# A change to a kernel

A Trainium2 kernel in raw Bass. Each change is traced through the code before it is run; then its result is given, and at the end why.

## The inputs

The reference program's inputs, by name, type and shape:

~~~text
L0_attn_x: float32 [2, 1024, 128]
L0_attn_W_attn: float32 [128, 384]
L0_attn_b_attn: float32 [384]
L0_attn_W_proj: float32 [128, 128]
L0_attn_b_proj: float32 [128]
L0_ffn_Wqkv: float32 [6, 128, 3072]
L0_ffn_q_scale: float32 [6, 64]
L0_ffn_k_scale: float32 [6, 64]
L0_ffn_Wo: float32 [6, 1024, 128]
L0_ffn_ln_g: float32 [6, 128]
L0_ffn_ln_b: float32 [6, 128]
L0_ffn_W1: float32 [6, 128, 682]
L0_ffn_b1: float32 [6, 682]
L0_ffn_W2: float32 [6, 341, 128]
L0_ffn_b2: float32 [6, 128]
~~~

## The kernel

This version passes the check below. Parts that the changes do not touch are left out, as marked.

~~~python
import concourse.bass as bass
from concourse import mybir
from contextlib import ExitStack
B, N, C, P = 2, 1024, 128, 128
TILES = B * N // P
PER_SEQ = N // P
DEPTH, HEADS, WIN = 6, 16, 32
D = 64
DA = C // HEADS
INNER = HEADS * D
FF = int(C * 4 * 2 / 3)
KEYS = WIN + P
HALF = P // 2
SPAN = HALF + WIN
FF_CHUNKS = [(0, 128), (128, 128), (256, FF - 256)]
CHUNKS = HEADS // 2
ROWS = 32
PER_ROW = ROWS // DA
SUPER = 4
SUPERS = TILES // SUPER
HB = 8 * D
PAR = 9
EPS = 1e-5
QK_AT, V_AT = [0, 1, 2, 4], [3, 5]
COLUMN = [0, INNER, HB, 2 * INNER, INNER + HB, 2 * INNER + HB]
def build(nc, x, Wa, ba, Wp, bp, Wqkv, Wo, scales, W1, W2, par, rope, ident, identb, mask, select, out):
    f32, f32r, bf16 = mybir.dt.float32, mybir.dt.float32r, mybir.dt.bfloat16
    ALU, ACT, AX = mybir.AluOpType, mybir.ActivationFunctionType, mybir.AxisListType
    ctx = ExitStack()
    with ctx:
        def sb(name, shape, dt=f32):
            return ctx.enter_context(nc.sbuf_tensor(name, shape, dt))
        def sem(name):
            return ctx.enter_context(nc.semaphore(name))
# ... lines 35 to 48 left out
        idf = sb("idf", [P, P])
        idb = sb("idb", [P, P], mybir.dt.uint16)
        sel = sb("sel", [P, PER_ROW])
        bias_c = sb("bias_c", [P, 3])
        bias_q = sb("bias_q", [P, 1])
        msk = sb("msk", [P, TILES, SPAN], mybir.dt.uint16)
        vspace = sb("vspace", [P, 4 * INNER])
        vw = vspace[0:SPAN, :].rearrange("p (r h c) -> p r h c", r=2, h=2)
        at = [0]
        def first_only(columns):
            at[0] += columns
            return vspace[:, at[0] - columns:at[0]]
        wa = first_only(3 * C)
        bias_p = first_only(C)
# ... lines 63 to 65 left out
        prob1 = first_only(8 * SPAN).rearrange("p (h k) -> p h k", h=8)
        pT1 = first_only(8 * P)[0:SPAN, :].rearrange("p (h q) -> p h q", h=8)
# ... lines 68 to 86 left out
        v_nat = sb("v_nat", [P, 2, INNER])
        nmax = sb("nmax", [P, 2, HEADS])
        prob = sb("prob", [P, 8, SPAN])
        lsum = sb("lsum", [P, 2, HEADS])
        linv = sb("linv", [P, 2, HEADS])
        pT = sb("pT", [SPAN, 8, P])
        o_nat = sb("o_nat", [P, 2, HB])
        oT = sb("oT", [P, 2, HB])
        used = 2 * 3 * SUPER * P
# ... lines 96 to 103 left out
        veps = sb("veps", [P, TILES])
        rstd = sb("rstd", [P, TILES])
        bank = [ctx.enter_context(nc.psum_tensor(f"bank{i}", [P, 512], f32)) for i in range(8)]
        PJ, SB, OB, YB = bank[0:2], bank[2:4], bank[5], bank[7]
        RING = {4: bank[4], 6: bank[6]}
        S1, QKV = (bank[2:4], bank[0:2]), bank[7]
        PROB1, PT1 = (prob[:, :, :], prob1), (pT[:, :, :], pT1)
        phase = sem("phase")
        x_in = [sem(f"x_in{s}") for s in range(SUPERS)]
        c_loaded = sem("c_loaded")
# ... lines 114 to 116 left out
        init_done = sem("init_done")
# ... lines 118 to 132 left out
        tp_full, tp_free, prev_ready = sem("tp_full"), sem("tp_free"), sem("prev_ready")
        s_ready, max_ready, p_ready = sem("s_ready"), sem("max_ready"), sem("p_ready")
        pt_full, pt_evac, pv_done = sem("pt_full"), sem("pt_evac"), sem("pv_done")
        v_seen = [sem("v_seen0"), sem("v_seen1")]
        v_prev = [sem("v_prev0"), sem("v_prev1")]
        linv_ready, o_evac = sem("linv_ready"), sem("o_evac")
        ot_full, ot_evac = sem("ot_full"), sem("ot_evac")
        wo_done, y_free = sem("wo_done"), sem("y_free")
        f_x, f_t1, f_st, f_eps, f_pow, f_xn, f_t2, f_xnT = (sem(n) for n in (
            "f_x", "f_t1", "f_st", "f_eps", "f_pow", "f_xn", "f_t2", "f_xnT"))
        f_gate, f_act, f_up, f_hid, f_down, f_out = (sem(n) for n in (
            "f_gate", "f_act", "f_up", "f_hid", "f_down", "f_out"))
        out_ready, out_stored = sem("out_ready"), sem("out_stored")
        CONSTS = 16 * 9
        def at_least(eng, s, value):
            if not (isinstance(value, int) and value <= 0):
                eng.wait_ge(s, value)
        def begin(eng, k):
            at_least(eng, phase, 4 * k)
        def end(eng):
            eng.drain().then_inc(phase, 1)
        T1, T2, GATE, UP, DOWN = bank[0:2], bank[6], (bank[2], bank[4]), (bank[3], bank[5]), bank[7]
        def tiles(eng, tile, close, base):
            tile(base, 0, 0, True, False)
            tile(base + 1, 1, 1, False, False)
            with eng.Fori(1, TILES // 2 - 1) as i:
                tile(base + i * 2, i * 2, 0, False, False)
                tile(base + i * 2 + 1, i * 2 + 1, 1, False, False)
            tile(base + TILES - 2, TILES - 2, 0, False, False)
            tile(base + TILES - 1, TILES - 1, 1, False, True)
            close(base + TILES - 1, TILES - 1, 1)
        def layers(eng, layer):
# ... lines 165 to 167 left out
            layer(DEPTH - 1, True)
        def seen(t, p):
            return t * 16 + (32 if p == 0 else 16)
        def prev_in(t, p):
            return t * 8 + (0 if p == 0 else 8)
        block = ctx.enter_context(nc.Block())
        @block.sync
        def _(eng):
            for s in range(SUPERS):
                eng.dma_start(x_nat[:, s * SUPER:(s + 1) * SUPER, :],
                              x[s * SUPER * P:(s + 1) * SUPER * P, :].rearrange("(t p) c -> p t c", p=P)
                              ).then_inc(x_in[s], 16)
            for dst, src in ((idf[:, :], ident), (idb[:, :], identb), (wa, Wa), (wp, Wp),
                             (bias_c[:, :], ba), (bias_p, bp), (msk[:, :, :], mask),
                             (rope0[:, :, :, :], rope), (sel[:, :], select)):
                eng.dma_start(dst, src).then_inc(c_loaded, 16)
            def move_first(t, p, last=False):
                eng.wait_ge(a_v, t + 1)
                at_least(eng, a_pv, t * 2 - 2)
                eng.dma_start(vw1[WIN:SPAN, p, 0, :], v_nat[0:HALF, p, 0:C]).then_inc(a_seen[p], 16)
                eng.dma_start(vw1[:, p, 1, :], v_nat[WIN:P, p, 0:C]).then_inc(a_seen[p], 16)
                if not last:
                    at_least(eng, a_pv, t * 2)
                    eng.dma_start(vw1[0:WIN, 1 - p, 0, :], v_nat[P - WIN:P, p, 0:C]).then_inc(a_before[1 - p], 16)
            def move_values(t, p, last=False):
                eng.wait_ge(pj_act, t * 6 + 6)
                at_least(eng, pv_done, t * 2 - 2)
                eng.dma_start(vw[WIN:SPAN, p, 0, :], v_nat[0:HALF, p, :]).then_inc(v_seen[p], 16)
                eng.dma_start(vw[:, p, 1, :], v_nat[WIN:P, p, :]).then_inc(v_seen[p], 16)
                if not last:
                    at_least(eng, pv_done, t * 2)
                    eng.dma_start(vw[0:WIN, 1 - p, 0, :], v_nat[P - WIN:P, p, :]).then_inc(v_prev[1 - p], 16)
            for l in range(DEPTH):
                t0 = l * TILES
                if l == 0:
                    eng.dma_start(scl[:, :, :], scales[l, :, :, :]).then_inc(scl_loaded, 16)
                    eng.dma_start(wqkv0, Wqkv[l, :, :]).then_inc(qkv_loaded, 16)
                    eng.dma_start(wo[:, :, :], Wo[l, :, :].rearrange("(i p) c -> p i c", p=P)).then_inc(wo_loaded, 16)
                    eng.dma_start(w1[:, :], W1[l, :, :]).then_inc(ffn_loaded, 16)
                    eng.dma_start(w2[:, :, :], W2[l, :, :].rearrange("(i p) c -> p i c", p=P)).then_inc(ffn_loaded, 16)
                    eng.dma_start(vec[:, :], par[l, :, :]).then_inc(ffn_loaded, 16)
                    move_first(0, 0)
                    move_first(1, 1)
# ... lines 211 to 241 left out
        def _(eng):
            def pow_norm(k, g):
                eng.wait_ge(n_eps, k * SUPERS + g + 1)
                nc.gpsimd.tensor_tensor(rstd[:, g * SUPER:(g + 1) * SUPER], veps[:, g * SUPER:(g + 1) * SUPER],
                                        half_neg[:, 0:SUPER], ALU.pow).then_inc(n_pow, 1)
# ... lines 247 to 309 left out
            for k in (1, 2):
                for g in range(SUPERS):
                    pow_norm(k, g)
            nc.gpsimd.memset(vw[0:WIN, 0, 0, :], 0.0).then_inc(init_done, 1)
            eng.wait_ge(init_done, 10)
            end(eng)
            begin(eng, 3)
            rotate(0)
            def layer(l, last):
                with eng.Fori(1, TILES) as n:
                    rotate((n + l * TILES) * 4)
                for s in range(SUPERS):
                    F = l * SUPERS + s
# ... lines 323 to 337 left out
        def _(eng):
            def lnT(k):
                for s in range(SUPERS):
                    K = k * SUPERS + s
# ... lines 342 to 352 left out
            def copy_input(n, p):
                lo = C // 2
                nc.scalar.activation(xs[0:lo, p, :], xA[0:lo, n, 1:P + 1], ACT.Copy).then_inc(xs_ready, 1)
                nc.scalar.activation(xs[lo:C, p, :], xA[lo:C, n, 0:P], ACT.Copy).then_inc(xs_ready, 1)
# ... lines 357 to 391 left out
            def heads_out_first(t):
                eng.wait_ge(a_ot_full, t + 1)
                at_least(eng, a_wo, t)
                nc.scalar.activation(oT[:, 0, 0:P], RING[4][:, 0:P], ACT.Identity, bias=bias_c[:, 2:3]).then_inc(a_ot_evac, 1)
            def exps(t, p, G, b):
                eng.wait_ge(max_ready, t * 4 + (2 * G + b + 1))
                at_least(eng, pt_full, t * 4 + (2 * G + b - 1))
                for i in range(4):
                    head = 8 * G + 2 * i + b
                    last = nc.scalar.activation(
                        prob[:, 4 * b + i, :], SB[b][:, i * SPAN:(i + 1) * SPAN], ACT.Exp,
                        bias=nmax[:, p, 8 * G + 4 * b + i:8 * G + 4 * b + i + 1], accum_out=lsum[:, p, head:head + 1])
                last.then_inc(p_ready, 1)
            def probs_out(t, G, b, at):
                eng.wait_ge(pt_full, t * 4 + (2 * G + b + 1))
                at_least(eng, pv_done, t * 2 + G)
                nc.scalar.activation(pT[:, 4 * b:4 * b + 4, :], RING[at][0:SPAN, :].rearrange("p (h q) -> p h q", h=4),
                                     ACT.Copy).then_inc(pt_evac, 1)
            def square(t, j, fresh=False):
                eng.wait_ge(pj_ready, t * 6 + (QK_AT[j] + 1))
                if not (fresh and j < 2):
                    at_least(eng, n2_ready, t * 4 + (j - 1))
                nc.scalar.activation(sq[:, j % 2, :], PJ[QK_AT[j] % 2][:, :], ACT.Square).then_inc(pj_act, 1)
            def values(t, p, j):
                eng.wait_ge(pj_ready, t * 6 + (V_AT[j] + 1))
                at_least(eng, v_seen[p], seen(t, p) - 32)
                at_least(eng, v_prev[1 - p], t * 8 - (0 if p == 0 else 8))
                nc.scalar.activation(v_nat[:, p, j * HB:(j + 1) * HB], PJ[V_AT[j] % 2][:, :], ACT.Copy).then_inc(pj_act, 1)
            def heads_out_T(t, G, at):
                eng.wait_ge(ot_full, t * 2 + (G + 1))
                at_least(eng, wo_done, t * 2 + (G - 1))
                nc.scalar.activation(oT[:, G, :], RING[at][:, :], ACT.Copy).then_inc(ot_evac, 1)
            def heads_T(t, p, j, at):
                eng.wait_ge(tp_full, t * 4 + (j + 1))
                at_least(eng, s_ready, t * 2 - 2)
                src = RING[at][:, :].rearrange("p (g q) -> p g q", g=4)
                g0 = 4 * (j // 2)
                dst = qT[:, p, g0:g0 + 4, :] if j % 2 == 0 else kT[:, p, g0:g0 + 4, WIN:KEYS]
                nc.scalar.activation(dst, src, ACT.Copy).then_inc(tp_free, 1)
# ... lines 431 to 476 left out
            def layer(l, last):
                t0 = l * TILES
                def tile(t, n, p, opening, closing):
                    if closing:
                        shifted(l, 0)
                        shifted(l, 1)
                    exps(t, p, 0, 0)
                    if not closing:
                        square(t + 1, 0)
                    heads_T(t, p, 2, 6 if opening else 4)
                    if not opening:
                        heads_out_T(t - 1, 1, 6)
                    exps(t, p, 0, 1)
                    if not closing:
                        square(t + 1, 1)
                    heads_T(t, p, 3, 4)
                    if not closing and not (isinstance(n, int) and n == TILES - 2):
                        copy_input(n + 2, p)
                    probs_out(t, 0, 0, 6)
                    if not closing:
                        square(t + 1, 2)
                    probs_out(t, 0, 1, 4)
                    exps(t, p, 1, 0)
                    exps(t, p, 1, 1)
                    if closing:
                        normed_T(0)
                    else:
                        values(t + 1, 1 - p, 0)
                        heads_T(t + 1, 1 - p, 0, 6)
                    probs_out(t, 1, 0, 4)
                    if closing:
                        normed_T(1)
                    else:
                        square(t + 1, 3)
                        values(t + 1, 1 - p, 1)
                        heads_T(t + 1, 1 - p, 1, 6)
                    probs_out(t, 1, 1, 6)
                    heads_out_T(t, 0, 4)
                def normed_T(s):
                    F = l * SUPERS + s
                    if s == 0:
                        eng.wait_ge(ffn_loaded, (l + 1) * 48)
                    eng.wait_ge(f_t2, F + 1)
                    if s >= 2:
                        eng.wait_ge(f_up, (F - 1) * 3)
                    nc.scalar.activation(xnT[:, s % 2, :], T2[:, :], ACT.Identity, scale=vec[:, 0:1],
                                         bias=vec[:, 1:2]).then_inc(f_xnT, 1)
                def gate(s, i):
                    m = FF_CHUNKS[i][1]
# ... lines 526 to 568 left out
        def _(eng):
# ... lines 570 to 610 left out
            def residual_first(t, n):
                eng.wait_ge(a_wo, t + 1)
                nc.vector.tensor_tensor(y_nat[:, n, :], RING[6][:, 0:C], bias_p, ALU.add).then_inc(a_y, 1)
            def copy_prev_first(t, n, p):
                at_least(eng, a_k, t)
                at_least(eng, a_keys, t - 1)
                nc.vector.tensor_scalar(kT[:, p, 0, 0:WIN], kT[:, 1 - p, 0, P:KEYS], follows[:, bass.ds(n, 1)], None,
                                        ALU.mult).then_inc(a_prev, 1)
            def maxima(t, p, G):
                for b in range(2):
                    eng.wait_ge(s_ready, t * 2 + (G + 1))
                    nc.vector.tensor_reduce(nmax[:, p, 8 * G + 4 * b:8 * G + 4 * b + 4],
                                            SB[b][:, 0:4 * SPAN].rearrange("p (h k) -> p h k", h=4),
                                            AX.X, ALU.max, negate=True).then_inc(max_ready, 1)
            def heads_out(t, p, G):
                eng.wait_ge(pv_done, t * 2 + (G + 1))
                hs = slice(8 * G, 8 * G + 8)
                nc.vector.reciprocal(linv[:, p, hs], lsum[:, p, hs]).then_inc(linv_ready, 1)
                eng.wait_ge(linv_ready, t * 2 + (G + 1))
                nc.vector.tensor_tensor(
                    o_nat[:, G, :].rearrange("p (h d) -> p h d", d=D), OB[:, :].rearrange("p (h d) -> p h d", d=D),
                    linv[:, p, hs].rearrange("p (h o) -> p h o", o=1).to_broadcast([P, 8, D]),
                    ALU.mult).then_inc(o_evac, 1)
            def residual(t, n):
                eng.wait_ge(wo_done, t * 2 + 2)
                nc.vector.tensor_tensor(xB[:, n + 1, 0:1], YB[:, P - 1:P], xA[:, n, P:P + 1], ALU.add)
                nc.vector.tensor_tensor(xB[:, n, 1:P + 1], YB[:, 0:P], xA[:, n, 1:P + 1], ALU.add
                                        ).then_inc(y_free, 1)
            def copy_prev(t, n, p):
                at_least(eng, tp_free, t * 4)
                at_least(eng, s_ready, t * 2 - 2)
                nc.vector.tensor_scalar(kT[:, p, :, 0:WIN], kT[:, 1 - p, :, P:KEYS], follows[:, bass.ds(n, 1)], None,
                                        ALU.mult).then_inc(prev_ready, 1)
            def input_rest(t, n, p):
                eng.wait_ge(xs_ready, t * 2 + 2)
# ... lines 646 to 746 left out
            def layer(l, last):
                t0 = l * TILES
                def norm_stats(s):
                    F = l * SUPERS + s
# ... lines 751 to 759 left out
                def norm(s):
                    F = l * SUPERS + s
                    eng.wait_ge(f_pow, F + 1)
                    if s:
                        eng.wait_ge(f_t2, F)
                    for j in range(SUPER):
                        last = nc.vector.tensor_scalar(xn[:, j, :], T1[s % 2][:, j * C:(j + 1) * C], mv[:, j, 0:1],
                                                       rstd[:, j:j + 1], ALU.subtract, ALU.mult)
                    last.then_inc(f_xn, 1)
# ... lines 769 to 783 left out
                def tile(t, n, p, opening, closing):
                    maxima(t, p, 0)
                    if closing:
                        norm_stats(0)
                    if not opening:
                        heads_out(t - 1, 1 - p, 1)
                        if not (isinstance(n, int) and n == 1):
                            residual(t - 2, n - 2)
                    if closing:
                        norm(0)
                        norm_stats(1)
                    else:
                        rotary(t + 1, n + 1, 0)
                        rotary(t + 1, n + 1, 1)
                    maxima(t, p, 1)
                    if closing:
                        norm(1)
                    else:
                        rotary(t + 1, n + 1, 2)
                    heads_out(t, p, 0)
                    if not closing:
                        copy_prev(t + 1, n + 1, 1 - p)
                        if not (isinstance(n, int) and n == TILES - 2):
                            input_rest(t + 2, n + 2, p)
                        rotary(t + 1, n + 1, 3)
                def close(t, n, p):
                    eng.wait_ge(y_free, t0 + PER_SEQ)
                    nc.vector.memset(xB[:, PER_SEQ, 0:1], 0.0).then_inc(edge, 1)
                    residual(t - 1, n - 1)
                    heads_out(t, p, 1)
                    residual(t, n)
                tiles(eng, tile, close, t0)
# ... lines 816 to 858 left out
        def _(eng):
# ... lines 860 to 954 left out
            def scores(t, n, p, G):
                eng.wait_ge(tp_free, t * 4 + (2 * G + 2))
                eng.wait_ge(prev_ready, t + 1)
                at_least(eng, p_ready, t * 4 + 2 * G)
                for b in range(2):
                    nc.tensor.matmul(SB[b][:, 0:4 * SPAN], idb[:, :].bitcast(bf16),
                                     msk[:, n, :].bitcast(bf16).rearrange("p (o k) -> p o k", o=1).to_broadcast([P, 4, SPAN]),
                                     start=True, stop=False, skip_group_check=True)
                for i in range(4):
                    g, cols = 4 * G + i, slice(i * SPAN, (i + 1) * SPAN)
                    for half in range(2):
                        qs, ks = slice(half * HALF, (half + 1) * HALF), slice(half * HALF, half * HALF + SPAN)
                        for b in range(2):
                            rows = slice(b * D, (b + 1) * D)
                            last = nc.tensor.matmul(SB[b][qs, cols], qT[rows, p, g, qs], kT[rows, p, g, ks],
                                                    start=False, stop=True, skip_group_check=True)
                last.then_inc(s_ready, 1)
            def transpose_probs(t, G, b, at):
                eng.wait_ge(p_ready, t * 4 + (2 * G + b + 1))
                for i in range(4):
                    last = nc.tensor.transpose(RING[at][0:SPAN, i * P:(i + 1) * P], prob[:, 4 * b + i, :], idf[:, :])
                last.then_inc(pt_full, 1)
            def weigh_values(t, p, G):
                eng.wait_ge(pt_evac, t * 4 + (2 * G + 2))
                at_least(eng, o_evac, t * 2 + G)
                eng.wait_ge(v_seen[p], seen(t, p))
                at_least(eng, v_prev[p], prev_in(t, p))
                for i in range(4):
                    for b in range(2):
                        head, a = 8 * G + 2 * i + b, (2 * i + b) * D
                        for half in range(2):
                            qs = slice(half * HALF, (half + 1) * HALF)
                            last = nc.tensor.matmul(OB[qs, a:a + D], pT[:, 4 * b + i, qs],
                                                    vw[:, p, half, head * D:(head + 1) * D], start=True, stop=True,
                                                    skip_group_check=True)
                last.then_inc(pv_done, 1)
            def project(t, p, x, fresh=False):
                if x == 0:
                    eng.wait_ge(xs_rest, t * 2 + 2)
                if not (fresh and x < 2):
                    at_least(eng, pj_act, t * 6 + (x - 1))
                    if x in (0, 2, 3, 4):
                        at_least(eng, pj_dve, t * 4 + {0: 0, 2: 1, 3: 2, 4: 3}[x])
                hi, rest = w_hi[:, COLUMN[x]:COLUMN[x] + HB], w_lo[:, COLUMN[x]:COLUMN[x] + HB]
                nc.tensor.matmul(PJ[x % 2][:, :], xs[:, p, :], hi, start=True, stop=False)
                nc.tensor.matmul(PJ[x % 2][:, :], xs[:, p, :], rest, start=False, stop=False)
                nc.tensor.matmul(PJ[x % 2][:, :], xs_lo[:, p, :], hi, start=False, stop=True).then_inc(pj_ready, 1)
            def transpose_heads(t, j, at):
                eng.wait_ge(w_ready, t * 4 + (j + 1))
                for i in range(4):
                    last = nc.tensor.transpose(RING[at][:, i * P:(i + 1) * P], w_nat[:, j % 2, i * P:(i + 1) * P], idf[:, :])
                last.then_inc(tp_full, 1)
            def transpose_out(t, G, at):
                eng.wait_ge(o_evac, t * 2 + (G + 1))
                for i in range(4):
                    last = nc.tensor.transpose(RING[at][:, i * P:(i + 1) * P], o_nat[:, G, i * P:(i + 1) * P], idf[:, :])
                last.then_inc(ot_full, 1)
            def project_out(t, G):
                eng.wait_ge(ot_evac, t * 2 + (G + 1))
                if G == 0:
                    at_least(eng, y_free, t)
                for i in range(4):
                    last = nc.tensor.matmul(YB[:, 0:P], wo[:, 4 * G + i, :], oT[:, G, i * P:(i + 1) * P],
                                            start=G == 0 and i == 0, stop=G == 1 and i == 3)
                last.then_inc(wo_done, 1)
# ... lines 1020 to 1048 left out
            def layer(l, last):
                t0 = l * TILES
                def transpose_in(s):
                    F = l * SUPERS + s
# ... lines 1053 to 1056 left out
                def transpose_normed(s):
                    eng.wait_ge(f_xn, l * SUPERS + s + 1)
                    for j in range(SUPER):
                        last = nc.tensor.transpose(T2[:, j * P:(j + 1) * P], xn[:, j, :], idf[:, :])
                    last.then_inc(f_t2, 1)
# ... lines 1062 to 1074 left out
                def down(s):
                    F = l * SUPERS + s
# ... lines 1077 to 1084 left out
                def tile(t, n, p, opening, closing):
# ... lines 1086 to 1094 left out
                    if opening:
                        eng.wait_ge(tp_free, t * 4 + 1)
                    else:
                        eng.wait_ge(ot_evac, t * 2 - 1)
                    transpose_heads(t, 2, 6 if opening else 4)
                    if not opening:
                        eng.wait_ge(pt_evac, t * 4)
                        transpose_out(t - 1, 1, 6)
                        project_out(t - 1, 0)
                    if closing:
                        transpose_in(1)
                    else:
                        project(t + 1, 1 - p, 1)
                    eng.wait_ge(tp_free, t * 4 + (2 if opening else 3))
                    transpose_heads(t, 3, 4)
                    if opening:
                        eng.wait_ge(tp_free, t * 4 + 3)
                    else:
                        eng.wait_ge(ot_evac, t * 2)
                    transpose_probs(t, 0, 0, 6)
                    if not closing:
                        project(t + 1, 1 - p, 2)
                    eng.wait_ge(tp_free, t * 4 + 4)
                    transpose_probs(t, 0, 1, 4)
                    scores(t, n, p, 1)
                    if not closing:
                        project(t + 1, 1 - p, 3)
                    eng.wait_ge(pt_evac, t * 4 + 1)
                    if closing:
                        transpose_normed(0)
                    else:
                        transpose_heads(t + 1, 0, 6)
                    weigh_values(t, p, 0)
                    eng.wait_ge(pt_evac, t * 4 + 2)
                    transpose_probs(t, 1, 0, 4)
                    if not opening:
                        project_out(t - 1, 1)
                    if closing:
                        eng.wait_ge(f_xnT, l * SUPERS + 1)
                        transpose_normed(1)
                    else:
                        project(t + 1, 1 - p, 4)
                        project(t + 1, 1 - p, 5)
                        eng.wait_ge(tp_free, t * 4 + 5)
                        transpose_heads(t + 1, 1, 6)
                    eng.wait_ge(pt_evac, t * 4 + 3)
                    transpose_out(t, 0, 4)
                    if closing:
                        eng.wait_ge(f_xnT, l * SUPERS + 2)
                    else:
                        eng.wait_ge(tp_free, t * 4 + 6)
                    transpose_probs(t, 1, 1, 6)
                def close_layer(t, n, p):
                    gate_up(0, 0)
                    weigh_values(t, p, 1)
                    project_out(t, 0)
                    eng.wait_ge(ot_evac, t * 2 + 1)
                    transpose_out(t, 1, 4)
                    project_out(t, 1)
                eng.wait_ge(wo_loaded, (l + 1) * 16)
                tiles(eng, tile, close_layer, t0)
                for s in range(SUPERS):
# ... lines 1157 to 1181 left out
def _constants():
    import numpy as np
    f = np.float32
    half = np.arange(0, D, 2, dtype=f)
    inv_freq = (f(1.0) / f(10000.0) ** (half / f(D))).astype(f)
    t = np.arange(N, dtype=f)
    freqs = t[:, None] * inv_freq[None, :]
    freqs = np.concatenate([freqs, freqs], -1)
    base = (half + f(0.4 * D)) / f(1.4 * D)
    scale = base[None, :] ** ((t - f(N // 2)) / f(WIN // 2))[:, None]
    scale = np.concatenate([scale, scale], -1).astype(f)
    cos, sin = np.cos(freqs), np.sin(freqs)
    sign = np.concatenate([-np.ones(D // 2, f), np.ones(D // 2, f)])
    inv = f(1.0) / scale
    tabs = np.stack([cos * scale, sin * sign * scale, cos * inv * f(8), sin * sign * inv * f(8)])
    rope = tabs.reshape(4, PER_SEQ, P, D).transpose(2, 0, 1, 3).astype(f)
    i = np.arange(P)[:, None]
    tile = np.arange(TILES)[:, None, None] % PER_SEQ
    key = np.arange(SPAN)[None, :] + np.where(i < HALF, -WIN, WIN)
    seen = (key <= i) & (key >= i - WIN)
    mask = np.where(seen[None] & ((key >= 0)[None] | (tile > 0)), 0.0, -1e30).transpose(1, 0, 2).astype(f)
    eye = np.eye(P, dtype=f)
    def bf16_bits(a):
        return (np.ascontiguousarray(a).view(np.uint32) >> 16).astype(np.uint16)
    return np.ascontiguousarray(rope), eye, bf16_bits(eye), bf16_bits(mask)
def kernel(L0_attn_x, L0_attn_W_attn, L0_attn_b_attn, L0_attn_W_proj, L0_attn_b_proj, L0_ffn_Wqkv, L0_ffn_q_scale,
           L0_ffn_k_scale, L0_ffn_Wo, L0_ffn_ln_g, L0_ffn_ln_b, L0_ffn_W1, L0_ffn_b1, L0_ffn_W2, L0_ffn_b2):
    import numpy as np
    import concourse.bacc as bacc
    from concourse.bass_utils import run_bass_kernel_spmd
    A = np.ascontiguousarray
    rope, eye, eyeb, mask = _constants()
    def swap(s):
        return np.concatenate([s[:, D // 2:], s[:, :D // 2]], -1)
    qs, ks = np.asarray(L0_ffn_q_scale), np.asarray(L0_ffn_k_scale)
    scales = np.stack([qs, swap(qs), ks, swap(ks)], 1)
    scales = A(np.broadcast_to(scales[:, None], (DEPTH, P, 4, D)))
    par = np.zeros((DEPTH, P, PAR), np.float32)
# ... lines 1220 to 1226 left out
    ins = {
        "x": A(np.asarray(L0_attn_x).reshape(B * N, C)), "w_attn": A(L0_attn_W_attn),
        "b_attn": A(np.asarray(L0_attn_b_attn).reshape(3, C).T), "w_proj": A(L0_attn_W_proj),
        "b_proj": A(np.broadcast_to(np.asarray(L0_attn_b_proj), (P, C))), "w_qkv": A(L0_ffn_Wqkv),
        "w_o": A(L0_ffn_Wo), "scales": scales, "w_1": A(L0_ffn_W1), "w_2": w2, "vectors": par, "rope": rope,
        "identity": eye, "identity_bf16": eyeb, "mask": mask, "select": np.tile(np.repeat(np.eye(PER_ROW, dtype=np.float32), DA, 0), (P // ROWS, 1)),
    }
    nc = bacc.Bacc("TRN2", target_bir_lowering=False, num_devices=1)
    aps = [nc.dram_tensor(k, a.shape, mybir.dt.from_np(a.dtype), kind="ExternalInput").ap() for k, a in ins.items()]
    out = nc.dram_tensor("out", (B * N, C), mybir.dt.float32, kind="ExternalOutput").ap()
# ... lines 1237 to 1240 left out
~~~

## The check

Each version is built for the chip and then run in the instruction-level simulator with its race detector on. The run must end, and the outputs must be finite and agree with the reference within bounds. A version can fail by a data race, a semaphore race, a deadlock, NaN or inf, wrong values, a read of memory that it has not written, or a refusal by the build. The simulator fills memory that was never written with NaN and refuses most reads of bytes that still belong to an earlier tile. The race detector takes semaphore waits and drains, with what follows from them, as order. Queue order serves between TensorE's matmuls and transposes, except in the row-tile case below; on another engine it does not order a compute instruction's write after an earlier compute instruction's read, whatever the distance. It also counts as data races, when nothing orders them, two engines on one PSUM bank and 32-partition quadrant, reads included; two matmuls from different row tiles of one tiling mode into one bank and quadrant; and two Pool instructions in which different Q7 cores both read or both write the same 16 partitions, the cores being counted from each operand's start partition. A wait on an engine's compute instruction covers its earlier compute instructions. Most reads of SBUF or PSUM bytes last written under another tensor's name are refused, padding included.

## Change 1, to the kernel above

~~~diff
--- before.py
+++ after.py
@@ -12,6 +12,7 @@
 KEYS = WIN + P
 HALF = P // 2
 SPAN = HALF + WIN
+BLOCKS, SEEN = P // WIN, 2 * WIN
 FF_CHUNKS = [(0, 128), (128, 128), (256, FF - 256)]
 CHUNKS = HEADS // 2
 ROWS = 32
@@ -23,7 +24,7 @@
 EPS = 1e-5
 QK_AT, V_AT = [0, 1, 2, 4], [3, 5]
 COLUMN = [0, INNER, HB, 2 * INNER, INNER + HB, 2 * INNER + HB]
-def build(nc, x, Wa, ba, Wp, bp, Wqkv, Wo, scales, W1, W2, par, rope, ident, identb, mask, select, out):
+def build(nc, x, Wa, ba, Wp, bp, Wqkv, Wo, scales, W1, W2, par, rope, ident, identb, mask, mask_block, select, out):
     f32, f32r, bf16 = mybir.dt.float32, mybir.dt.float32r, mybir.dt.bfloat16
     ALU, ACT, AX = mybir.AluOpType, mybir.ActivationFunctionType, mybir.AxisListType
     ctx = ExitStack()
@@ -52,8 +53,9 @@
         bias_c = sb("bias_c", [P, 3])
         bias_q = sb("bias_q", [P, 1])
         msk = sb("msk", [P, TILES, SPAN], mybir.dt.uint16)
+        mskB = sb("mskB", [P, TILES, SEEN], mybir.dt.uint16)
         vspace = sb("vspace", [P, 4 * INNER])
-        vw = vspace[0:SPAN, :].rearrange("p (r h c) -> p r h c", r=2, h=2)
+        vw = vspace[:, :].rearrange("p (r w c) -> p r w c", r=2, w=BLOCKS)
         at = [0]
         def first_only(columns):
             at[0] += columns
@@ -87,9 +89,10 @@
         v_nat = sb("v_nat", [P, 2, INNER])
         nmax = sb("nmax", [P, 2, HEADS])
         prob = sb("prob", [P, 8, SPAN])
+        probs = prob[:, :, :].rearrange("p h k -> p (h k)")[:, 0:8 * SEEN]
         lsum = sb("lsum", [P, 2, HEADS])
         linv = sb("linv", [P, 2, HEADS])
-        pT = sb("pT", [SPAN, 8, P])
+        pT = sb("pT", [P, 8, P])
         o_nat = sb("o_nat", [P, 2, HB])
         oT = sb("oT", [P, 2, HB])
         used = 2 * 3 * SUPER * P
@@ -104,10 +107,11 @@
         veps = sb("veps", [P, TILES])
         rstd = sb("rstd", [P, TILES])
         bank = [ctx.enter_context(nc.psum_tensor(f"bank{i}", [P, 512], f32)) for i in range(8)]
-        PJ, SB, OB, YB = bank[0:2], bank[2:4], bank[5], bank[7]
+        PJ, SB, YB = bank[0:2], bank[2:4], bank[7]
+        OB, O2 = bank[5], (bank[5][:, 0:HB // 2], bank[7][:, P:P + HB // 2])
         RING = {4: bank[4], 6: bank[6]}
         S1, QKV = (bank[2:4], bank[0:2]), bank[7]
-        PROB1, PT1 = (prob[:, :, :], prob1), (pT[:, :, :], pT1)
+        PROB1, PT1 = (prob[:, :, :], prob1), (pT[0:SPAN, :, :], pT1)
         phase = sem("phase")
         x_in = [sem(f"x_in{s}") for s in range(SUPERS)]
         c_loaded = sem("c_loaded")
@@ -133,6 +137,7 @@
         tp_full, tp_free, prev_ready = sem("tp_full"), sem("tp_free"), sem("prev_ready")
         s_ready, max_ready, p_ready = sem("s_ready"), sem("max_ready"), sem("p_ready")
         pt_full, pt_evac, pv_done = sem("pt_full"), sem("pt_evac"), sem("pv_done")
+        pv_begun = sem("pv_begun")
         v_seen = [sem("v_seen0"), sem("v_seen1")]
         v_prev = [sem("v_prev0"), sem("v_prev1")]
         linv_ready, o_evac = sem("linv_ready"), sem("o_evac")
@@ -143,7 +148,7 @@
         f_gate, f_act, f_up, f_hid, f_down, f_out = (sem(n) for n in (
             "f_gate", "f_act", "f_up", "f_hid", "f_down", "f_out"))
         out_ready, out_stored = sem("out_ready"), sem("out_stored")
-        CONSTS = 16 * 9
+        CONSTS = 16 * 10
         def at_least(eng, s, value):
             if not (isinstance(value, int) and value <= 0):
                 eng.wait_ge(s, value)
@@ -170,6 +175,10 @@
             return t * 16 + (32 if p == 0 else 16)
         def prev_in(t, p):
             return t * 8 + (0 if p == 0 else 8)
+        def seen_block(t, p):
+            return 4 * seen(t, p)
+        def prev_block(t, p):
+            return 2 * prev_in(t, p)
         block = ctx.enter_context(nc.Block())
         @block.sync
         def _(eng):
@@ -178,7 +187,7 @@
                               x[s * SUPER * P:(s + 1) * SUPER * P, :].rearrange("(t p) c -> p t c", p=P)
                               ).then_inc(x_in[s], 16)
             for dst, src in ((idf[:, :], ident), (idb[:, :], identb), (wa, Wa), (wp, Wp),
-                             (bias_c[:, :], ba), (bias_p, bp), (msk[:, :, :], mask),
+                             (bias_c[:, :], ba), (bias_p, bp), (msk[:, :, :], mask), (mskB[:, :, :], mask_block),
                              (rope0[:, :, :, :], rope), (sel[:, :], select)):
                 eng.dma_start(dst, src).then_inc(c_loaded, 16)
             def move_first(t, p, last=False):
@@ -192,11 +201,20 @@
             def move_values(t, p, last=False):
                 eng.wait_ge(pj_act, t * 6 + 6)
                 at_least(eng, pv_done, t * 2 - 2)
-                eng.dma_start(vw[WIN:SPAN, p, 0, :], v_nat[0:HALF, p, :]).then_inc(v_seen[p], 16)
-                eng.dma_start(vw[:, p, 1, :], v_nat[WIN:P, p, :]).then_inc(v_seen[p], 16)
+                for b in range(2):
+                    eng.dma_start(vw[b * SEEN + WIN:(b + 1) * SEEN, p, 0, :].rearrange("p (g c) -> p g c", g=2),
+                                  four_heads(p, b, 0, WIN)).then_inc(v_seen[p], 16)
+                for w in range(1, BLOCKS):
+                    for b in range(2):
+                        eng.dma_start(vw[b * SEEN:(b + 1) * SEEN, p, w, :].rearrange("p (g c) -> p g c", g=2),
+                                      four_heads(p, b, (w - 1) * WIN, SEEN)).then_inc(v_seen[p], 16)
                 if not last:
                     at_least(eng, pv_done, t * 2)
-                    eng.dma_start(vw[0:WIN, 1 - p, 0, :], v_nat[P - WIN:P, p, :]).then_inc(v_prev[1 - p], 16)
+                    for b in range(2):
+                        eng.dma_start(vw[b * SEEN:b * SEEN + WIN, 1 - p, 0, :].rearrange("p (g c) -> p g c", g=2),
+                                      four_heads(p, b, P - WIN, WIN)).then_inc(v_prev[1 - p], 16)
+            def four_heads(p, b, row, rows):
+                return v_nat[row:row + rows, p, :].rearrange("p (g b c) -> p g b c", g=2, b=2)[:, :, b, :]
             for l in range(DEPTH):
                 t0 = l * TILES
                 if l == 0:
@@ -310,7 +328,7 @@
             for k in (1, 2):
                 for g in range(SUPERS):
                     pow_norm(k, g)
-            nc.gpsimd.memset(vw[0:WIN, 0, 0, :], 0.0).then_inc(init_done, 1)
+            nc.gpsimd.memset(vw[:, 0, 0, :], 0.0).then_inc(init_done, 1)
             eng.wait_ge(init_done, 10)
             end(eng)
             begin(eng, 3)
@@ -395,17 +413,19 @@
                 nc.scalar.activation(oT[:, 0, 0:P], RING[4][:, 0:P], ACT.Identity, bias=bias_c[:, 2:3]).then_inc(a_ot_evac, 1)
             def exps(t, p, G, b):
                 eng.wait_ge(max_ready, t * 4 + (2 * G + b + 1))
-                at_least(eng, pt_full, t * 4 + (2 * G + b - 1))
+                at_least(eng, pt_full, t * 2 + G)
                 for i in range(4):
-                    head = 8 * G + 2 * i + b
+                    h = 2 * i + b
+                    slot = 2 * (h % 4) + h // 4
                     last = nc.scalar.activation(
-                        prob[:, 4 * b + i, :], SB[b][:, i * SPAN:(i + 1) * SPAN], ACT.Exp,
-                        bias=nmax[:, p, 8 * G + 4 * b + i:8 * G + 4 * b + i + 1], accum_out=lsum[:, p, head:head + 1])
+                        probs[:, slot * SEEN:(slot + 1) * SEEN], SB[b][:, (4 * G + i) * SEEN:(4 * G + i + 1) * SEEN], ACT.Exp,
+                        bias=nmax[:, p, 8 * G + 4 * b + i:8 * G + 4 * b + i + 1],
+                        accum_out=lsum[:, p, 8 * G + h:8 * G + h + 1])
                 last.then_inc(p_ready, 1)
-            def probs_out(t, G, b, at):
-                eng.wait_ge(pt_full, t * 4 + (2 * G + b + 1))
-                at_least(eng, pv_done, t * 2 + G)
-                nc.scalar.activation(pT[:, 4 * b:4 * b + 4, :], RING[at][0:SPAN, :].rearrange("p (h q) -> p h q", h=4),
+            def probs_out(t, G, at):
+                eng.wait_ge(pt_full, t * 2 + (G + 1))
+                at_least(eng, pv_done, t * 2 + (G - 1))
+                nc.scalar.activation(pT[:, 4 * G:4 * G + 4, :], RING[at][:, :].rearrange("p (h q) -> p h q", h=4),
                                      ACT.Copy).then_inc(pt_evac, 1)
             def square(t, j, fresh=False):
                 eng.wait_ge(pj_ready, t * 6 + (QK_AT[j] + 1))
@@ -414,8 +434,8 @@
                 nc.scalar.activation(sq[:, j % 2, :], PJ[QK_AT[j] % 2][:, :], ACT.Square).then_inc(pj_act, 1)
             def values(t, p, j):
                 eng.wait_ge(pj_ready, t * 6 + (V_AT[j] + 1))
-                at_least(eng, v_seen[p], seen(t, p) - 32)
-                at_least(eng, v_prev[1 - p], t * 8 - (0 if p == 0 else 8))
+                at_least(eng, v_seen[p], seen_block(t, p) - 128)
+                at_least(eng, v_prev[1 - p], t * 16 - (0 if p == 0 else 16))
                 nc.scalar.activation(v_nat[:, p, j * HB:(j + 1) * HB], PJ[V_AT[j] % 2][:, :], ACT.Copy).then_inc(pj_act, 1)
             def heads_out_T(t, G, at):
                 eng.wait_ge(ot_full, t * 2 + (G + 1))
@@ -492,26 +512,24 @@
                     heads_T(t, p, 3, 4)
                     if not closing and not (isinstance(n, int) and n == TILES - 2):
                         copy_input(n + 2, p)
-                    probs_out(t, 0, 0, 6)
                     if not closing:
                         square(t + 1, 2)
-                    probs_out(t, 0, 1, 4)
+                    probs_out(t, 0, 6)
                     exps(t, p, 1, 0)
                     exps(t, p, 1, 1)
                     if closing:
                         normed_T(0)
                     else:
                         values(t + 1, 1 - p, 0)
-                        heads_T(t + 1, 1 - p, 0, 6)
-                    probs_out(t, 1, 0, 4)
+                        heads_T(t + 1, 1 - p, 0, 4)
+                        square(t + 1, 3)
+                    probs_out(t, 1, 4 if closing else 6)
                     if closing:
                         normed_T(1)
                     else:
-                        square(t + 1, 3)
                         values(t + 1, 1 - p, 1)
-                        heads_T(t + 1, 1 - p, 1, 6)
-                    probs_out(t, 1, 1, 6)
-                    heads_out_T(t, 0, 4)
+                        heads_T(t + 1, 1 - p, 1, 4)
+                    heads_out_T(t, 0, 4 if closing else 6)
                 def normed_T(s):
                     F = l * SUPERS + s
                     if s == 0:
@@ -620,17 +638,19 @@
                 for b in range(2):
                     eng.wait_ge(s_ready, t * 2 + (G + 1))
                     nc.vector.tensor_reduce(nmax[:, p, 8 * G + 4 * b:8 * G + 4 * b + 4],
-                                            SB[b][:, 0:4 * SPAN].rearrange("p (h k) -> p h k", h=4),
+                                            SB[b][:, 4 * G * SEEN:4 * (G + 1) * SEEN].rearrange("p (h k) -> p h k", h=4),
                                             AX.X, ALU.max, negate=True).then_inc(max_ready, 1)
             def heads_out(t, p, G):
                 eng.wait_ge(pv_done, t * 2 + (G + 1))
-                hs = slice(8 * G, 8 * G + 8)
-                nc.vector.reciprocal(linv[:, p, hs], lsum[:, p, hs]).then_inc(linv_ready, 1)
+                nc.vector.reciprocal(linv[:, p, 8 * G:8 * G + 8], lsum[:, p, 8 * G:8 * G + 8]).then_inc(linv_ready, 1)
                 eng.wait_ge(linv_ready, t * 2 + (G + 1))
-                nc.vector.tensor_tensor(
-                    o_nat[:, G, :].rearrange("p (h d) -> p h d", d=D), OB[:, :].rearrange("p (h d) -> p h d", d=D),
-                    linv[:, p, hs].rearrange("p (h o) -> p h o", o=1).to_broadcast([P, 8, D]),
-                    ALU.mult).then_inc(o_evac, 1)
+                for b in range(2):
+                    h0 = 8 * G + 4 * b
+                    last = nc.vector.tensor_tensor(
+                        o_nat[:, G, b * HB // 2:(b + 1) * HB // 2].rearrange("p (h d) -> p h d", d=D),
+                        O2[b].rearrange("p (h d) -> p h d", d=D),
+                        linv[:, p, h0:h0 + 4].rearrange("p (h o) -> p h o", o=1).to_broadcast([P, 4, D]), ALU.mult)
+                last.then_inc(o_evac, 1)
             def residual(t, n):
                 eng.wait_ge(wo_done, t * 2 + 2)
                 nc.vector.tensor_tensor(xB[:, n + 1, 0:1], YB[:, P - 1:P], xA[:, n, P:P + 1], ALU.add)
@@ -955,37 +975,39 @@
             def scores(t, n, p, G):
                 eng.wait_ge(tp_free, t * 4 + (2 * G + 2))
                 eng.wait_ge(prev_ready, t + 1)
-                at_least(eng, p_ready, t * 4 + 2 * G)
+                at_least(eng, p_ready, t * 4 + (2 * G - 2))
                 for b in range(2):
-                    nc.tensor.matmul(SB[b][:, 0:4 * SPAN], idb[:, :].bitcast(bf16),
-                                     msk[:, n, :].bitcast(bf16).rearrange("p (o k) -> p o k", o=1).to_broadcast([P, 4, SPAN]),
+                    nc.tensor.matmul(SB[b][:, 4 * G * SEEN:4 * (G + 1) * SEEN], idb[:, :].bitcast(bf16),
+                                     mskB[:, n, :].bitcast(bf16).rearrange("p (o k) -> p o k", o=1).to_broadcast([P, 4, SEEN]),
                                      start=True, stop=False, skip_group_check=True)
                 for i in range(4):
-                    g, cols = 4 * G + i, slice(i * SPAN, (i + 1) * SPAN)
-                    for half in range(2):
-                        qs, ks = slice(half * HALF, (half + 1) * HALF), slice(half * HALF, half * HALF + SPAN)
+                    g, cols = 4 * G + i, slice((4 * G + i) * SEEN, (4 * G + i + 1) * SEEN)
+                    for w in range(BLOCKS):
+                        qs, ks = slice(w * WIN, (w + 1) * WIN), slice(w * WIN, w * WIN + SEEN)
                         for b in range(2):
                             rows = slice(b * D, (b + 1) * D)
                             last = nc.tensor.matmul(SB[b][qs, cols], qT[rows, p, g, qs], kT[rows, p, g, ks],
                                                     start=False, stop=True, skip_group_check=True)
                 last.then_inc(s_ready, 1)
-            def transpose_probs(t, G, b, at):
-                eng.wait_ge(p_ready, t * 4 + (2 * G + b + 1))
+            def transpose_probs(t, G, at):
+                eng.wait_ge(p_ready, t * 4 + (2 * G + 2))
                 for i in range(4):
-                    last = nc.tensor.transpose(RING[at][0:SPAN, i * P:(i + 1) * P], prob[:, 4 * b + i, :], idf[:, :])
+                    last = nc.tensor.transpose(RING[at][:, i * P:(i + 1) * P], probs[:, 2 * i * SEEN:2 * (i + 1) * SEEN],
+                                               idf[:, :])
                 last.then_inc(pt_full, 1)
             def weigh_values(t, p, G):
-                eng.wait_ge(pt_evac, t * 4 + (2 * G + 2))
+                eng.wait_ge(pt_evac, t * 2 + (G + 1))
                 at_least(eng, o_evac, t * 2 + G)
-                eng.wait_ge(v_seen[p], seen(t, p))
-                at_least(eng, v_prev[p], prev_in(t, p))
+                eng.wait_ge(v_seen[p], seen_block(t, p))
+                at_least(eng, v_prev[p], prev_block(t, p))
+                eng.sem_inc(pv_begun, 1)
                 for i in range(4):
-                    for b in range(2):
-                        head, a = 8 * G + 2 * i + b, (2 * i + b) * D
-                        for half in range(2):
-                            qs = slice(half * HALF, (half + 1) * HALF)
-                            last = nc.tensor.matmul(OB[qs, a:a + D], pT[:, 4 * b + i, qs],
-                                                    vw[:, p, half, head * D:(head + 1) * D], start=True, stop=True,
+                    for w in range(BLOCKS):
+                        qs = slice(w * WIN, (w + 1) * WIN)
+                        for b in range(2):
+                            rows = slice(b * SEEN, (b + 1) * SEEN)
+                            last = nc.tensor.matmul(O2[b][qs, i * D:(i + 1) * D], pT[rows, 4 * G + i, qs],
+                                                    vw[rows, p, w, (4 * G + i) * D:(4 * G + i + 1) * D], start=True, stop=True,
                                                     skip_group_check=True)
                 last.then_inc(pv_done, 1)
             def project(t, p, x, fresh=False):
@@ -1095,10 +1117,10 @@
                     if opening:
                         eng.wait_ge(tp_free, t * 4 + 1)
                     else:
-                        eng.wait_ge(ot_evac, t * 2 - 1)
+                        eng.wait_ge(tp_free, t * 4 + 2)
                     transpose_heads(t, 2, 6 if opening else 4)
                     if not opening:
-                        eng.wait_ge(pt_evac, t * 4)
+                        eng.wait_ge(ot_evac, t * 2 - 1)
                         transpose_out(t - 1, 1, 6)
                         project_out(t - 1, 0)
                     if closing:
@@ -1107,26 +1129,28 @@
                         project(t + 1, 1 - p, 1)
                     eng.wait_ge(tp_free, t * 4 + (2 if opening else 3))
                     transpose_heads(t, 3, 4)
+                    if not closing:
+                        project(t + 1, 1 - p, 2)
                     if opening:
                         eng.wait_ge(tp_free, t * 4 + 3)
                     else:
                         eng.wait_ge(ot_evac, t * 2)
-                    transpose_probs(t, 0, 0, 6)
-                    if not closing:
-                        project(t + 1, 1 - p, 2)
-                    eng.wait_ge(tp_free, t * 4 + 4)
-                    transpose_probs(t, 0, 1, 4)
+                    transpose_probs(t, 0, 6)
                     scores(t, n, p, 1)
                     if not closing:
                         project(t + 1, 1 - p, 3)
-                    eng.wait_ge(pt_evac, t * 4 + 1)
                     if closing:
+                        eng.wait_ge(pt_evac, t * 2 + 1)
                         transpose_normed(0)
                     else:
-                        transpose_heads(t + 1, 0, 6)
+                        eng.wait_ge(tp_free, t * 4 + 4)
+                        transpose_heads(t + 1, 0, 4)
                     weigh_values(t, p, 0)
-                    eng.wait_ge(pt_evac, t * 4 + 2)
-                    transpose_probs(t, 1, 0, 4)
+                    if closing:
+                        eng.wait_ge(tp_free, t * 4 + 4)
+                    else:
+                        eng.wait_ge(pt_evac, t * 2 + 1)
+                    transpose_probs(t, 1, 4 if closing else 6)
                     if not opening:
                         project_out(t - 1, 1)
                     if closing:
@@ -1136,14 +1160,9 @@
                         project(t + 1, 1 - p, 4)
                         project(t + 1, 1 - p, 5)
                         eng.wait_ge(tp_free, t * 4 + 5)
-                        transpose_heads(t + 1, 1, 6)
-                    eng.wait_ge(pt_evac, t * 4 + 3)
-                    transpose_out(t, 0, 4)
-                    if closing:
-                        eng.wait_ge(f_xnT, l * SUPERS + 2)
-                    else:
-                        eng.wait_ge(tp_free, t * 4 + 6)
-                    transpose_probs(t, 1, 1, 6)
+                        transpose_heads(t + 1, 1, 4)
+                    eng.wait_ge(pt_evac, t * 2 + 2)
+                    transpose_out(t, 0, 4 if closing else 6)
                 def close_layer(t, n, p):
                     gate_up(0, 0)
                     weigh_values(t, p, 1)
@@ -1200,17 +1219,21 @@
     key = np.arange(SPAN)[None, :] + np.where(i < HALF, -WIN, WIN)
     seen = (key <= i) & (key >= i - WIN)
     mask = np.where(seen[None] & ((key >= 0)[None] | (tile > 0)), 0.0, -1e30).transpose(1, 0, 2).astype(f)
+    row, kk = i % WIN, np.arange(SEEN)[None, :]
+    block = (kk >= row) & (kk <= row + WIN)
+    there = (kk >= WIN) | (i >= WIN)
+    mask_block = np.where(block[None] & (there[None] | (tile > 0)), 0.0, -1e30).transpose(1, 0, 2).astype(f)
     eye = np.eye(P, dtype=f)
     def bf16_bits(a):
         return (np.ascontiguousarray(a).view(np.uint32) >> 16).astype(np.uint16)
-    return np.ascontiguousarray(rope), eye, bf16_bits(eye), bf16_bits(mask)
+    return np.ascontiguousarray(rope), eye, bf16_bits(eye), bf16_bits(mask), bf16_bits(mask_block)
 def kernel(L0_attn_x, L0_attn_W_attn, L0_attn_b_attn, L0_attn_W_proj, L0_attn_b_proj, L0_ffn_Wqkv, L0_ffn_q_scale,
            L0_ffn_k_scale, L0_ffn_Wo, L0_ffn_ln_g, L0_ffn_ln_b, L0_ffn_W1, L0_ffn_b1, L0_ffn_W2, L0_ffn_b2):
     import numpy as np
     import concourse.bacc as bacc
     from concourse.bass_utils import run_bass_kernel_spmd
     A = np.ascontiguousarray
-    rope, eye, eyeb, mask = _constants()
+    rope, eye, eyeb, mask, mask_block = _constants()
     def swap(s):
         return np.concatenate([s[:, D // 2:], s[:, :D // 2]], -1)
     qs, ks = np.asarray(L0_ffn_q_scale), np.asarray(L0_ffn_k_scale)
@@ -1229,7 +1252,7 @@
         "b_attn": A(np.asarray(L0_attn_b_attn).reshape(3, C).T), "w_proj": A(L0_attn_W_proj),
         "b_proj": A(np.broadcast_to(np.asarray(L0_attn_b_proj), (P, C))), "w_qkv": A(L0_ffn_Wqkv),
         "w_o": A(L0_ffn_Wo), "scales": scales, "w_1": A(L0_ffn_W1), "w_2": w2, "vectors": par, "rope": rope,
-        "identity": eye, "identity_bf16": eyeb, "mask": mask, "select": np.tile(np.repeat(np.eye(PER_ROW, dtype=np.float32), DA, 0), (P // ROWS, 1)),
+        "identity": eye, "identity_bf16": eyeb, "mask": mask, "mask_block": mask_block, "select": np.tile(np.repeat(np.eye(PER_ROW, dtype=np.float32), DA, 0), (P // ROWS, 1)),
     }
     nc = bacc.Bacc("TRN2", target_bir_lowering=False, num_devices=1)
     aps = [nc.dram_tensor(k, a.shape, mybir.dt.from_np(a.dtype), kind="ExternalInput").ap() for k, a in ins.items()]
~~~

### Trace

1. Hunks in order.
   - Constants `BLOCKS` = 4 and `SEEN` = 64; new input `mask_block` and new buffer `mskB` [128, 16, 64].
   - `vw` re-cut over all 128 partitions as r=2, w=4, c=512. New view `probs` of 512 columns; `pT` grows to 128 partitions.
   - PSUM: `O2` is `bank[5][:, 0:256]` and `bank[7][:, 128:384]`. `YB` stays `bank[7]`.
   - `pv_begun` added, `CONSTS` becomes 16 * 10, `seen_block` and `prev_block` added.
   - SP: `move_values` issues 8 DMAs per tile to `v_seen`, 2 to `v_prev`.
   - Pool: the memset covers `vw[:, 0, 0, :]`.
   - ACT: `exps`, `probs_out`, `values` counts and tile order.
   - DVE: `maxima` columns; `heads_out` reads both parts of `O2`.
   - PE: `scores`, `transpose_probs`, `weigh_values`, tile order and ring banks.
   - Host: mask building and inputs.

2. Is the constants count right? The DMA list goes from 9 to 10 entries, 16 each, so 160 matches `CONSTS = 16 * 10`. `mskB` is filled by SP under its own name. It adds 16*64*2 = 2048 bytes per partition. `pT` only gains partitions. The total cannot be formed from the printed lines, and the growth is small.

3. `vw` shape: 2*4*512 = 4096 = `4 * INNER`. Block w=0 gets rows b*64+32 up to (b+1)*64 from `v_nat` rows 0..31. Rows b*64 up to b*64+32 come from the previous tile's last 32 rows, or from the memset. Blocks 1..3 read 64 rows from 0, 32 and 64, and the last ends at 128. All rows have a writer under `vspace`. The widened memset covers columns 0:512 of `vspace`, inside the columns the old one covered. It remains in the phase-2 part of Pool's program, before `end(eng)` and `begin(eng, 3)`.

4. DMA counts: each tile makes 2 + 3*2 = 8 increments of 16 = 128 on `v_seen[p]`. `seen_block(0, 0)` = 4*32 = 128; `seen_block(1, 1)` = 4*(16+16) = 128; t=2 gives 256. `v_prev` gets 32 per move: `prev_block(1, 1)` = 32 and `prev_block(2, 0)` = 32. `values(2, 0, j)` waits `v_seen[0]` for 128 and `v_prev[1]` for 32, so tile 0's DMAs have finished reading before `v_nat[:, 0]` is rewritten. These counts agree.

5. Head order: are the right values weighed? In `exps`, h = 2i+b and slot = 2*(h%4)+h//4. For h=5 the slot is 3: columns 192:256, the upper half of pair 1. After the transpose, `pT` rows 64:128 of slot 4G+1 hold head 8G+5. `four_heads` with b=1 puts heads 8G+4..8G+7 into the upper rows, column (4G+1)*64 being head 8G+5. `O2[1]` columns 64:128 then receive it, and `heads_out` uses `linv` at 8G+4+1. The mapping is consistent.

6. Scores banks: both G now live in `SB[b]`, columns G*256. Could `scores(t, 1)` write while ACT reads G=0? Its own `p_ready` wait is only for 4t, but `transpose_probs(t, 0, 6)` stands ahead on PE and waits `p_ready` 4t+2. `maxima` of G=0 precedes those exponentials through `max_ready`. For the next tile, `transpose_probs(t-1, 1, ...)` has waited for `p_ready` 4t. No overlap there. G=1's start clears bits of a G=0 group that is already complete.

7. Row tiles: `scores` and `weigh_values` use rows b*64 with b choosing the bank, so two row tiles of that mode never share a bank and quadrant. Start partitions 0/64 and 0/32/64/96 fit the tile positions the Trainium skill gives in its TensorE page.

8. Ring for a middle tile. Bank 4: `heads_T(t, 2)`, `heads_T(t, 3)`, then `transpose_heads(t+1, 0, 4)` after `tp_free` 4t+4, and `transpose_heads(t+1, 1, 4)` after 4t+5. Bank 6: `transpose_out(t-1, 1)`, probabilities G=0 after `ot_evac` 2t, G=1 after `pt_evac` 2t+1, and `transpose_out(t, 0)` after 2t+2. ACT takes them in the same order. `square(t+1, 3)` needs `project(t+1, ..., 4)`, which PE reaches after `p_ready` 4t+4, already given by ACT. No cycle appears in the printed lines. `pv_begun` has no waiter in the diff, so its increment orders nothing.

9. Bank 7, accumulation. PE in a middle tile, say t=2: `project_out(1, 0)` opens the `YB` group with start, then `weigh_values(2, p, 0)` runs, then `project_out(1, 1)` continues with start False. Does the middle call touch the group? `O2[1]` is in bank 7 and each matmul has `start=True`; w=0..3 visits all four quadrants. The Trainium skill's PSUM page says such a start clears the written-bits of the whole 2 KiB bank on the quadrants written. The first matmul of `project_out(1, 1)` therefore overwrites columns 0:128, and G=0's four products are lost. That gives wrong values on every schedule.

10. Bank 7, two engines. After `weigh_values(2, p, 0)` raises `pv_done` to 5, DVE's `heads_out(2, p, 0)` waits for 5 and reads `O2[1]` in bank 7, partitions 0..127. PE goes on to `transpose_probs(2, 1, 6)`, then `project_out(1, 1)`, which writes `YB[:, 0:P]` in the same bank and quadrants. What orders them?
    - `project_out(1, 1)` waits `ot_evac` 4, given by `heads_out_T(1, 1, 6)`, which depends on `o_evac` 4 from tile 1.
    - The transposition waits `p_ready` 12 and `pt_evac` 5, which lead to ACT and `maxima`, all before `heads_out(2, p, 0)` in DVE order.
    - `o_evac` 5 is first waited for by `weigh_values(2, p, 1)` or `transpose_out(2, 0, 6)`, both after `project_out(1, 1)`.
    - In the other direction DVE waits only for `pv_done` 5, incremented before that projection.

    Neither side is ordered. Disjoint columns do not help: the PSUM page guards by bank and quadrant.

11. Other bank 7 pairs. `project_out(t-1, 0)` follows `transpose_out(t-1, 1, 6)`, which waits `o_evac` 2t, so it comes after `heads_out(t-1, ..., 1)`. `residual(t-2)` finishes before it through `y_free`. The placement of `weigh_values(t-1, ..., 1)` in ordinary tiles is in left-out lines and is not needed.

12. Ranking: step 9 shows wrong sums, which appear only when the output is compared. Step 10 shows an unordered PE write and DVE read on one bank and quadrant from the first tile after the opening, which the race detector meets during the run. The forecast is a data race on bank 7, with wrong values behind it.

Verdict before the run: it fails with a data race (chance of passing: 3 in 100).

### Result

The version failed with a data race.

~~~text
PsumBankConflict: PSUM bank conflict (core 0): DVE READ(bank7) and the earlier PE WRITE(bank7) both use PSUM bank 7, partitions 0-31, and nothing orders them: the earlier instruction is PE instruction #1420 and engine DVE is only synchronized with PE instructions through #1412.
Prior Instruction I-7817 :  PE Matmult out=[dt.float32@bank7_set:[[512, 128], [1, 128]]] in=[dt.float32@oT_set+896:[[1024, 128], [1, 128]], dt.float32@wo_set+896:[[1024, 128], [1, 128]]] start_tensor_calc=False stop_tensor_calc=True tile_size=(128, 128) tile_position=(0, 0)  update:S[wo_done]++1
Current Instruction I-4377 : DVE TensorTensor out=[dt.float32@o_nat_set+256:[[1024, 128], [1, 256]]] in=[dt.float32@bank7_set+128:[[512, 128], [1, 256]], dt.float32@linv_set+20:[[32, 128], [1, 4], [0, 64]]] op=AluOpType.mult  update:S[o_evac]++1
~~~

## Trying a fix

Step 10 found this race, with step 9 behind it. Write #1420 ends `project_out(0, 1)`; DVE's read I-4377 is `heads_out(1, 1, 0)`, synchronized through #1412, the end of `weigh_values(1, 1, 0)`. That projection must go first; `close_layer` repeats the slip against `residual(t - 1)` and `heads_out(t, p, 1)`.

~~~diff
--- before.py
+++ after.py
@@ -1146,4 +1146,6 @@
                         eng.wait_ge(tp_free, t * 4 + 4)
                         transpose_heads(t + 1, 0, 4)
+                    if not opening:
+                        project_out(t - 1, 1)
                     weigh_values(t, p, 0)
                     if closing:
@@ -1152,6 +1154,4 @@
                         eng.wait_ge(pt_evac, t * 2 + 1)
                     transpose_probs(t, 1, 4 if closing else 6)
-                    if not opening:
-                        project_out(t - 1, 1)
                     if closing:
                         eng.wait_ge(f_xnT, l * SUPERS + 1)
@@ -1166,8 +1166,9 @@
                 def close_layer(t, n, p):
                     gate_up(0, 0)
+                    eng.wait_ge(y_free, t)
                     weigh_values(t, p, 1)
-                    project_out(t, 0)
                     eng.wait_ge(ot_evac, t * 2 + 1)
                     transpose_out(t, 1, 4)
+                    project_out(t, 0)
                     project_out(t, 1)
                 eng.wait_ge(wo_loaded, (l + 1) * 16)
~~~

`pv_done` now covers the finished `YB` group, whose `ot_evac` 2t was already awaited, so its sums survive too. In ordinary tiles `residual(t - 1)` follows `heads_out(t, p, 1)`, and `project_out(t, 0)` waits `y_free` t. At the close, `y_free` t and the `o_evac` wait in `transpose_out` order both sides without a printed cycle. Risk remains in left-out lines: FFN use of bank 7, and bank 6 after the dropped `f_xnT` wait. Chance of passing: 77 in 100.

The patched version passed the check.

The run confirms that the two moved projections and the `y_free` wait together remove the race, with the outputs within bounds; no chip ran the patched version, and no hunk was tested alone. The patch cures the fault and keeps `O2` in bank 7. The `y_free` wait holds all of the closing `weigh_values(t, p, 1)`, its bank 5 matmuls included, until `residual(t - 1)` has read `YB`. The try's "must go first" is too strong: the close keeps both projections after `weigh_values`, behind a wait on `o_evac`, and that order also keeps the group whole. The forecast's bank 6 and FFN risks were guesses at left-out lines; neither showed.

## Why change 1 failed

The deciding rule is in the check's text and in the Trainium skill's PSUM page: two engines on one bank and quadrant need an order, whatever the columns. Before the change `OB` was `bank[5]` alone, away from `YB` in `bank[7]`, so the weighed values and the projection needed no order between them. The page reports a real `PSUM_COLLISION` with wrong data, so a chip run would be exposed too; not run.

The trace in hindsight. The forecast was right. Step 10 decided it: it names the `heads_out` read of `O2[1]` against `project_out(1, 1)` and finds no wait in either direction. Its t=2 counts (5, 4, 12, 5) recompute correctly, and the message shows the same pair at t=1. Step 9's lost G=0 sum is a second fault by the PSUM page's zero-region rule. No run showed it by itself; the patched version lacks it, since no `weigh_values` now falls between the two projections. Step 11 left the closing tile unexamined, where `weigh_values(t, p, 1)` could meet `residual(t - 1)` and `project_out(t, 0)` could meet `heads_out(t, p, 1)`. Steps 8 and 11 lean on left-out lines for the rest of the tile.

To carry over. When a change moves a matmul output into a PSUM bank that another accumulation already uses, list every PE write and every DVE or ACT access of that bank in issue order, the closing tile included. Check that each cross-engine pair on one bank and quadrant is ordered, by a wait or by what follows from waits, and that no other matmul's `start=True` on that bank and quadrant falls inside an open group.
